# A change to a kernel

A Trainium2 kernel in raw Bass. Each change is traced through the code before it is run; then its result is given, and at the end why.

## The inputs

From the reference program:

~~~python
kernel_name = 'mk_sandwich_d1_jaxref_r4_fa1a62'
~~~

The reference program's inputs, by name, type and shape:

~~~text
L0_attn_x: float32 [32, 512, 256]
L0_attn_Wq: float32 [256, 256]
L0_attn_Wk: float32 [256, 256]
L0_attn_Wv: float32 [256, 256]
L0_attn_Wo: float32 [256, 256]
L0_attn_W_down_kv: float32 [256, 64]
L0_attn_W_up_k: float32 [64, 256]
L0_attn_W_up_v: float32 [64, 256]
L0_ffn_weight: float32 [256, 256]
~~~

## The kernel

This version passes the check below. Parts that the changes do not touch are left out, as marked.

~~~python
from contextlib import ExitStack
import math
import numpy as np
import concourse.bass as bass
from concourse import mybir
ALU = mybir.AluOpType
ACT = mybir.ActivationFunctionType
AX = mybir.AxisListType
F32 = mybir.dt.float32
F16 = mybir.dt.float16
BF16 = mybir.dt.bfloat16
I32 = mybir.dt.int32
P = 128
# ... lines 14 to 20 left out
class Batch:
    def __init__(self, loop, offset, buffers, half=None, back=None):
        self.loop, self.offset, self.buffers, self.half, self.back = loop, offset, buffers, half, back
        self.rows = slice(0, 4) if half is None else slice(2 * half, 2 * half + 2)
        self.columns = slice(128 * self.rows.start, 128 * self.rows.stop)
        self.tiles = range(self.rows.start, self.rows.stop)
        self.last_part = 1 if half is None else half
        self.number = buffers * loop + offset
        self.slot = offset % buffers
        self.turn = loop + offset // buffers
        self.loads = self.number + (2 if buffers == 1 else 0)
        self.made = self.number + (1 if buffers == 1 else 0)
    def other(self, distance):
        return Batch(self.loop, self.offset + distance, self.buffers)
    @property
    def done(self):
# ... lines 37 to 43 stand in the diff
    **dict.fromkeys(("xT", "lat", "q", "k", "v", "q_split", "k_split"), "pre"),
# ... lines 45 to 51 stand in the diff
STEPS = 32
TENSOR_STEPS = {
    1: [("z", 0, 0), ("z", 1, 0), ("pv_end", 3, 0)], 3: [("xT", 0, 0), ("pv_end", 3, 1)], 5: [("xT", 1, 0), ("pv_end", 3, 2)],
# ... lines 55 to 66 stand in the diff
    8: [("heads_end", 3)], 10: [("lat", 0), ("q_split", 0), ("z_moments",)],
    15: [("x1_low", 0), ("x1_low", 1), ("k_split", 0), ("den_invert",), ("k_split", 1)], 17: [("v", 0)],
    18: [("heads", 0), ("act_scales",)], 20: [("v", 1), ("x_stats",), ("x_moments",), ("q_split", 1)], 25: [("heads", 1)],
    26: [("quantize",)], 27: [("y", 0)], 28: [("y", 1), ("y_stats",), ("y_moments",), ("heads", 2)],
# ... lines 71 to 89 stand in the diff
    ("x1_moments", 2, None), ("z_stats", 3, None), ("den_invert", 1, None), ("z_moments", 3, None), ("x1_low", 2, None, 0),
    ("x1_low", 2, None, 1), ("act_scales", 2, None), ("quantize", 2, None), ("y", 1, None, 0), ("y_stats", 1, 0), ("y_moments", 1, 0),
    ("y", 1, None, 1), ("y_stats", 1, 1), ("x1_make", 1, 0), ("y_moments", 1, 1), ("z", 2, None, 0), ("x1_stats", 1, 0),
    ("x1_moments", 1, 0), ("z", 2, None, 1), ("x1_make", 1, 1), ("x1_stats", 1, 1), ("x1_moments", 1, 1), ("z_stats", 2, None),
    ("z_moments", 2, None), ("x1_low", 1, 0, 0), ("x1_low", 1, 1, 1), ("act_scales", 1, 0), ("act_scales", 1, 1), ("quantize", 1, 0),
    ("quantize", 1, 1), ("z", 1, None, 0), ("z_stats", 1, 0), ("z_moments", 1, 0), ("z", 1, None, 1), ("z_stats", 1, 1),
    ("z_moments", 1, 1),
]
POOL_CLOSING = [
    ("x1_apply", 2, None), ("rstd4", 3, None), ("add_out", 3, None), ("heads_normalize", 1, 0), ("heads_normalize", 1, 1),
    ("rstd2", 1, 0), ("rstd2", 1, 1), ("x1_apply", 1, 0), ("x1_apply", 1, 1), ("rstd4", 2, None), ("add_out", 2, None), ("rstd4", 1, 0),
    ("rstd4", 1, 1), ("add_out", 1, 0), ("add_out", 1, 1),
# ... lines 102 to 108 stand in the diff
    table, age = {}, [0, 0, 0]
    for n, (stage, part, _) in enumerate(ORDER_ALL, 1):
        if (stage, part) in table:
            continue
        if stage in ("k", "v"):
# ... lines 114 to 117 left out
            table[stage, part] = age.index(min(age))
            age[table[stage, part]] = n
    return table
BANK = bank_table()
# ... lines 122 to 128 stand in the diff
CLOSING_BANKS = 7
CLOSING_BANK = closing_banks()
# ... lines 131 to 137 stand in the diff
OFF_UNITS = (
    ((0, RISE, 1, 3, 0), (1, FALL, 0, 1, 384)),
    ((1, RISE, 2, 2, 0), (2, FALL, 0, 2, 256)),
# ... lines 141 to 161 left out
):
    B, S, D = x.shape
    LAT = W_down.shape[1]
    H = 16
    HD = D // H
    DC = D // P
    T = S // P
# ... lines 169 to 178 left out
    with ExitStack() as ctx:
        def sb(name, shape, dt=F32):
            return ctx.enter_context(nc.sbuf_tensor(name, shape, dt))
        def sem(name):
            return ctx.enter_context(nc.semaphore(name))
        scores_ps = ctx.enter_context(nc.psum_tensor("scores_ps", [P, 4, S], F32))
        heads_ps = ctx.enter_context(nc.psum_tensor("heads_ps", [P, S], F32))
        misc_ps = ctx.enter_context(nc.psum_tensor("misc_ps", [P, 3, S], F32))
        def tokens(bank):
            return whole(bank).rearrange("p (t n) -> p t n", t=2)
        def whole(bank):
            return misc_ps[:, bank, :] if bank < 3 else scores_ps[:, bank - 3, :]
# ... lines 191 to 198 stand in the diff
            at = (tile - ver) * P
            return ver, slice(at, at + tiles * P)
        wq = sb("wq", [P, DC, D])
# ... lines 202 to 207 left out
        ident_bf = sb("ident_bf", [P, P], BF16)
# ... lines 209 to 215 left out
        zero = sb("zero", [P, 1])
# ... lines 217 to 221 left out
        xT = sb("xT", [P, DC, S])
# ... lines 223 to 245 left out
        q_int = x1_hl[:, 0].rearrange("p c n -> p (c n)").bitcast(BF16).rearrange("p (t n) -> p t n", t=T)
        q_intT = x1_hl[:, 1].rearrange("p c n -> p (c n)").bitcast(BF16).rearrange("p (c n) -> p c n", c=DC)
# ... lines 248 to 253 left out
                      var_eps=sb(f"ln{n}_var_eps", [P, T]), root=sb(f"ln{n}_root", [P, T]), rstd=sb(f"ln{n}_rstd", [P, T]),
                      neg_mean=sb(f"ln{n}_neg_mean", [P, T]), shift=sb(f"ln{n}_shift", [P, T]))
              for n in (1, 2, 3, 4)}
        q_dram = nc.dram_tensor("q_scratch", [DC, P, 2, SPAN], F16, kind="Internal").ap()
        k_dram = nc.dram_tensor("k_scratch", [DC, P, 2, SPAN], F16, kind="Internal").ap()
        den_dram = nc.dram_tensor("den_scratch", [2, 4, HQ, S], F32, kind="Internal").ap()
        SPREADS = 6
        q_flat = q_rep[:].rearrange("p a v n -> p (a v n)").bitcast(F32)
        k_flat = k_rep[:].rearrange("p a v n -> p (a v n)").bitcast(F32)
        q_full, q_head = q_flat[:, 0:DC * S].rearrange("p (c n) -> p c n", c=DC), q_flat[:, DC * S:(DC + 1) * S]
        k_full, k_head = k_flat[:, 0:DC * S].rearrange("p (c n) -> p c n", c=DC), k_flat[:, DC * S:(DC + 1) * S]
        row_max = absmax
# ... lines 266 to 284 left out
        tern_o = weight_in(q_int)
# ... lines 286 to 298 left out
        first_loaded, second_loaded, rest_loaded, constants = map(sem, ("first_loaded", "second_loaded", "rest_loaded", "constants"))
        ffn_loaded = sem("ffn_loaded")
        setup_dve, setup_pe, setup_act = map(sem, ("setup_dve", "setup_pe", "setup_act"))
        x_loaded = sem("x_loaded")
        res_loaded, out_stored = sem("res_loaded"), sem("out_stored")
        ln_stats, ln_moments, ln_eps_added, ln_rstd, ln_ready = (
            {n: sem(f"ln{n}_{what}") for n in ln} for what in ("stats_done", "moments_done", "eps_added", "rstd_done", "ready"))
        in_psum = {s: sem(f"{s}_in_psum") for s in PARTS}
        taken = {s: sem(f"{s}_taken") for s in PARTS}
        def part_count(stage, b, part):
# ... lines 309 to 314 stand in the diff
            "z_var_scaled", "z_rstd", "z_shift", "square_ready", "ws_steps", "g_max_raw"))
        den_ready, heads_compacted = sem("den_ready"), sem("heads_compacted")
        q_stored, k_stored = [sem("q_stored0"), sem("q_stored1")], [sem("k_stored0"), sem("k_stored1")]
        rep_spread = [sem("rep_spread0"), sem("rep_spread1")]
        scores_ready, diag_decayed, off_probs, diag_probs, pv_done, heads_taken = map(sem, (
            "scores_ready", "diag_decayed", "off_probs", "diag_probs", "pv_done", "heads_taken"))
        den_gathered, den_inverted, den_returned, den_spread_done, heads_ready = map(sem, (
            "den_gathered", "den_inverted", "den_returned", "den_spread_done", "heads_ready"))
        g_copied, g_scored, g_clamped, g_decayed, g_max, g_probs, g_turned, g_probsT, g_pv, g_taken = map(sem, (
# ... lines 324 to 337 left out
        def run_pipeline(eng, iteration, enter_loop=None):
            def one(i):
                iteration(0, i, {group: 0 <= i + distance < B for group, distance in DISTANCE_OF.items()})
# ... lines 341 to 343 left out
            with eng.Fori(0, (B - 6) // 2) as loop:
# ... lines 345 to 348 left out
            for i in range(B - 2, B):
                one(i)
        def closing(back, half=None):
            return Batch(0, B - back, 2, half, back)
        @block.sync
        def _(sp):
# ... lines 355 to 369 left out
            for dst, src in first:
                sp.dma_start(dst, src).then_inc(first_loaded, 16)
            sp.wait_ge(first_loaded, 16 * FIRST)
            for dst, src in second:
                sp.dma_start(dst, src).then_inc(second_loaded, 16)
            for dst, src in rest:
                sp.dma_start(dst, src).then_inc(rest_loaded, 16)
            def gather_den(b, heads_done, opened=0):
                sp.wait_ge(heads_done, opened + count(HQ, b, HQ))
                for g in range(4):
                    row = W32 * g + HD
                    sp.dma_start(den_dram[0, :, g], heads[row:row + 1, :, :]).then_inc(den_gathered, 16)
            def pack_den(b):
                sp.wait_ge(den_gathered, count(64, b, 64))
                packed = den_dram[0].rearrange("a g (s c) -> (a g s) c", s=8)
                sp.dma_start(den_packed[:], packed).then_inc(den_ready, 16)
            def compact(b, half, heads_done, opened=0):
                sp.wait_ge(heads_done, opened + count(HQ, b, 2 * (half + 1)))
                for g in range(4):
                    row = 64 * half + HD * g
                    sp.dma_start(heads_c[row:row + HD], heads[W32 * g:W32 * g + HD, 2 * half:2 * half + 2, :])\
                        .then_inc(heads_compacted, 16)
            def return_den(b):
                sp.wait_ge(den_inverted, b.number + 1)
                packed = den_dram[1].rearrange("a g (s c) -> (a g s) c", s=8)
                sp.dma_start(packed, den_inv[:]).then_inc(den_returned, 16)
            def spread_den(b):
                sp.wait_ge(den_returned, count(16, b, 16))
                for half in range(2):
                    for g in range(4):
                        row = 64 * half + HD * g
                        src = den_dram[1, 2 * half:2 * half + 2, g].unsqueeze(0).to_broadcast([HD, 2, S])
                        sp.dma_start(den_spread[row:row + HD], src).then_inc(den_spread_done, 16)
# ... lines 403 to 408 stand in the diff
            def store_k(b, c):
                sp.wait_ge(split_done, count(len(SPLITS), b, SPLITS.index(("k", c)) + 1))
                sp.dma_start(k_dram[c], k_hl[:, c]).then_inc(k_stored[c], 16)
            def spread(b, c):
                scored = STEPS * (c + 1) // 2
                if not (isinstance(b.number, int) and b.number == 0):
                    sp.wait_ge(scores_ready, count(STEPS, b.other(-1), scored))
                sp.wait_ge(q_stored[c], 16 * (b.number + 1))
# ... lines 417 to 419 left out
                for again in range(2):
                    sp.dma_start(q_rep[again:P:2, mine].rearrange("p a v n -> p a (v n)"), q_rows).then_inc(rep_spread[c], 16)
                sp.wait_ge(k_stored[c], 16 * (b.number + 1))
# ... lines 423 to 429 stand in the diff
                b = Batch(loop, offset, 2)
                for group, step, *part in SYNC_STEPS:
                    if present[group]:
                        if step == "compact" and part[0] == 0 and present["a"]:
                            sp.wait_ge(in_psum["y"], part_count("y", b.other(-1), 1))
                        steps[step](b.other(DISTANCE_OF[group]), *part)
            def opening_batch(b):
                store_q(b, 0)
                store_k(b, 0)
                spread(b, 0)
                store_k(b, 1)
                store_q(b, 1)
            opening_batch(Batch(0, 0, 2))
            def fast_path():
                run_pipeline(sp, iteration)
                for step, back, half, *part in SYNC_CLOSING:
                    steps[step](closing(back, half), *part)
                sp.wait_ge(out_stored, OPEN + 16 * (B + 1))
            def general_path():
                for c in range(DC):
                    sp.wait_ge(q_stored[c], 16)
                    sp.wait_ge(k_stored[c], 16)
                with sp.Fori(0, B) as i:
                    b = Batch(i, 0, 1)
                    gather_den(b, g_taken, OPEN)
                    compact(b, 0, g_taken, OPEN)
                    compact(b, 1, g_taken, OPEN)
# ... lines 457 to 462 stand in the diff
        @block.tensor
        def _(pe):
            mm = nc.tensor.matmul
            holder = [None] * CLOSING_BANKS
            def await_taken(stage, part, b):
                opened = OPEN if stage == "z" else 0
                if not (isinstance(b.number, int) and b.number < 0):
                    pe.wait_ge(taken[stage], opened + part_count(stage, b, part))
            def claim(stage, part, b, bank=None):
                bank = bank_of(stage, part, b) if bank is None else bank
                if holder[bank] is not None and holder[bank] != (stage, part, b):
                    await_taken(*holder[bank])
                holder[bank] = (stage, part, b)
                return bank
            def xT_stage(b, part, piece):
                pe.wait_ge(xn_ready, b.loads + 1)
                bank = claim("xT", part, b)
                for t in range(T):
                    ins = nc.tensor.transpose(misc_ps[:, bank, t * P:(t + 1) * P], xn[:, t, part * P:(part + 1) * P], ident[:])
                ins.then_inc(in_psum["xT"], 1)
            def lat_stage(b, part, piece):
                bank = claim("lat", part, b)
                pe.wait_ge(taken["xT"], part_count("xT", b, 1))
                for c in range(DC):
                    for half in range(2):
                        ins = mm(misc_ps[LAT * half:LAT * (half + 1), bank, 0:S // 2], w_lat[:, c, :],
                                 xT[:, c, half * S // 2:(half + 1) * S // 2], start=(c == 0), stop=(c == DC - 1))
                ins.then_inc(in_psum["lat"], 1)
            def q_stage(b, part, piece):
                if piece == 0:
                    claim("q", part, b)
                    pe.wait_ge(taken["xT"], part_count("xT", b, 1))
                ins = mm(misc_ps[:, BANK["q", part], :], wq[:, piece, part * P:(part + 1) * P], xT[:, piece, :],
                         start=(piece == 0), stop=(piece == DC - 1))
                if piece == DC - 1:
                    ins.then_inc(in_psum["q"], 1)
            def k_stage(b, part, piece):
                bank = claim("k", part, b)
                claim("k", part, b, bank + 1)
                pe.wait_ge(taken["lat"], part_count("lat", b, 0))
                for half in range(2):
                    rows = slice(LAT * half, LAT * (half + 1))
                    ins = mm(misc_ps[:, bank + half, (1 - half) * S // 2:(2 - half) * S // 2], w_up_k[rows, part * P:(part + 1) * P],
                             latT[rows, :], start=True, stop=True)
                ins.then_inc(in_psum["k"], 1)
            def v_stage(b, part, piece):
                bank = claim("v", 0, b)
                claim("v", 1, b, bank + 1)
                pe.wait_ge(taken["lat"], part_count("lat", b, 0))
                for n in range(2):
                    for half in range(2):
                        rows = slice(LAT * half, LAT * (half + 1))
                        ins = mm(tokens(bank + half)[:, n, :], latT[rows, n * P:(n + 1) * P], w_up_v[rows, :], start=True, stop=True)
                        if n == 1:
                            ins.then_inc(in_psum["v"], 1)
            def y_stage(b, part, piece):
                if piece == 0:
                    pe.wait_ge(heads_ready, b.done)
                    claim("y", part, b)
                t = 2 * part + piece
                for c in range(DC):
                    ins = mm(tokens(bank_of("y", part, b))[:, piece, :], heads_c[:, c, t * P:(t + 1) * P], wo[:, c, :],
                             start=(c == 0), stop=(c == DC - 1))
                if piece == 1:
                    ins.then_inc(in_psum["y"], 1)
            def x1T_stage(b, part, piece):
                pe.wait_ge(x1n_ready, b.done)
                bank = claim("x1T", part, b)
                if b.half is not None:
                    for t in b.tiles:
                        for c in range(DC):
                            ins = nc.tensor.transpose(tokens(bank)[:, c, (t % 2) * P:(t % 2 + 1) * P], x1n[:, t, c * P:(c + 1) * P], ident[:])
                    ins.then_inc(in_psum["x1T"], 1)
                    return
                for t in range(T):
                    ins = nc.tensor.transpose(whole(bank)[:, t * P:(t + 1) * P], x1n[:, t, part * P:(part + 1) * P], ident[:])
                ins.then_inc(in_psum["x1T"], 1)
            def xh_stage(b, part, piece):
                bank = claim("xh", part, b)
                pe.wait_ge(taken["x1T"], part_count("x1T", b, b.last_part))
                for n in range(2):
                    t = 2 * part + n
                    for c in range(DC):
                        for hl in range(2):
# ... lines 547 to 562 stand in the diff
                        ins = mm(tokens(bank)[:, n, :], q_intT[:, c, t * P:(t + 1) * P], ternary[:, c, :],
                                 start=(c == 0), stop=(c == DC - 1))
                ins.then_inc(in_psum["z"], 1)
            def emptied(b, h):
# ... lines 567 to 571 left out
            def scores(b, h, first):
# ... lines 573 to 582 left out
                for kt, kv, qv, qt, n, at in blocks:
                    for par in range(2):
                        rows = slice(64 * par, 64 * par + 64)
                        kv_, k_cols = columns(kv, kt)
                        qv_, q_cols = columns(qv, qt, n)
                        ins = mm(scores_ps[:, place + par, at:at + n * P], k_rep[rows, pair, kv_, k_cols],
                                 q_rep[rows, pair, qv_, q_cols], start=True, stop=True)
                ins.then_inc(scores_ready, 1)
            def pv(b, quad, kt):
                if kt == 0:
                    pe.wait_ge(diag_probs, count(HQ, b, quad + 1))
                    if quad == 0:
                        pe.wait_ge(taken["v"], part_count("v", b, 1))
                    if not (isinstance(b.number, int) and b.number == 0 and quad == 0):
                        pe.wait_ge(heads_taken, count(HQ, b, quad))
                for g in range(4):
                    at = (4 * quad + g) * VDIM
                    ins = mm(heads_ps[W32 * g:W32 * (g + 1), :], v_sb[:, b.slot, kt, at:at + W32],
# ... lines 601 to 607 stand in the diff
                for h in range(STEPS):
                    if own:
                        if h == 0:
                            pe.wait_ge(rep_spread[0], 16 * SPREADS * (b.number + 1))
                        if h == STEPS // 2:
                            pe.wait_ge(rep_spread[1], 16 * SPREADS * (b.number + 1))
                        scores(b, h, not post_a)
                    for stage, part, piece in TENSOR_STEPS.get(h, []):
                        if present[GROUP[stage]]:
                            stages[stage](b.other(DISTANCE[stage]), part, piece)
            def enter_loop(loop, b):
                for held in holder[:3]:
                    await_taken(*held)
                for stage, part, _ in ORDER_ALL:
                    before = b.other(DISTANCE[stage] - 1)
                    holder[BANK[stage, part]] = (stage, part, before)
                    if stage == "k":
                        holder[BANK[stage, part] + 1] = (stage, part, before)
                    if stage == "v":
                        holder[BANK[stage, part] + 1] = (stage, 1, before)
# ... lines 628 to 654 left out
            def turn_ternary():
                pe.wait_ge(rest_loaded, 16 * REST)
                pe.wait_ge(setup_dve, 3)
                for oc in range(DC):
                    for ic in range(DC):
                        nc.tensor.transpose(scores_ps[:, 0, :].bitcast(BF16).rearrange("p (c n) -> p c n", c=DC)[:, ic, oc * P:(oc + 1) * P],
                                            tern_o[:, oc, ic * P:(ic + 1) * P], ident_bf[:])
# ... lines 662 to 664 left out
            def opening_batch(b):
# ... lines 666 to 670 left out
                for piece in range(2):
                    q_stage(b, 0, piece)
# ... lines 673 to 680 left out
                for piece in range(2):
                    q_stage(b, 1, piece)
# ... lines 683 to 685 left out
            def fast_path():
                run_pipeline(pe, iteration, enter_loop)
                for stage, back, half, part, piece in TENSOR_CLOSING:
                    stages[stage](closing(back, half), part, piece)
            def general_path():
                for stage, parts in PARTS.items():
                    if GROUP[stage] == "pre":
                        pe.wait_ge(taken[stage], parts)
                with pe.Fori(0, B) as i:
                    b = Batch(i, 0, 1)
                    pe.wait_ge(taken["z"], OPEN + 2 * b.number)
                    holder[:] = [None] * CLOSING_BANKS
                    for stage, part, piece in GENERAL_ORDER["before"]:
                        stages[stage](b, part, piece)
# ... lines 700 to 720 left out
                    for stage, part, piece in GENERAL_ORDER["after"]:
                        stages[stage](b, part, piece)
            both_paths(pe, fast_path, general_path)
        @block.scalar
        def _(act):
            def x1T_take(b, part):
                act.wait_ge(in_psum["x1T"], part_count("x1T", b, part))
                if b.half is not None:
                    nc.scalar.activation(x1_hl[:, 0, :, b.columns], tokens(bank_of("x1T", part, b)), ACT.Copy).then_inc(x1_high, 1)
                    return
                nc.scalar.activation(x1_hl[:, 0, part, :], whole(bank_of("x1T", part, b)), ACT.Copy).then_inc(x1_high, 1)
            def load_x(b, part):
                if not (isinstance(b.number, int) and b.number == 0):
                    act.wait_ge(xn_ready, b.number)
                nc.scalar.dma_start(x_in[:], x_tok[b.number]).then_inc(x_loaded, 16)
            def load_res(b, part):
                if not (isinstance(b.number, int) and b.number == 0):
                    act.wait_ge(x1_ready, b.number)
                nc.scalar.dma_start(x_res[:], x_tok[b.number]).then_inc(res_loaded, 16)
            def round_x(b, t):
                if t == b.rows.start:
                    act.wait_ge(inv_ready, b.done)
                    if b.buffers == 2 and not (isinstance(b.number, int) and b.number == 0):
                        act.wait_ge(ffn_normed, b.number)
                ins = nc.scalar.activation(ffn[:, t, :], tokens(bank_of("xh", t // 2, b))[:, t % 2, :], ACT.Identity, bias=magic[:],
# ... lines 746 to 755 stand in the diff
                act.wait_ge(scores_ready, count(STEPS, b, h + 1))
                if two == 0 and unit == 1 and not (first and quad < 2):
                    act.wait_ge(pv_done, count(SLOTS, b, T * (quad - 1)))
# ... lines 759 to 767 left out
            def iteration(loop, offset, present):
                b = Batch(loop, offset, 2)
                own, post_a = present["own"], present["a"]
                for h in range(STEPS):
                    for stage, part in SCALAR_STEPS.get(h, []):
                        if present[GROUP[stage]]:
                            takes[stage](b.other(DISTANCE[stage]), part)
                    if own and h % 4:
                        off_exp(b, h, not post_a)
                    if own and h % 8 == 7:
                        diag_exp(b, h // 8)
            def opening_batch(b):
                load_x(b, 0)
# ... lines 781 to 785 left out
                load_x(b.other(1), 0)
# ... lines 787 to 791 left out
            def fast_path():
                run_pipeline(act, iteration)
                for stage, back, half, part in SCALAR_CLOSING:
                    takes[stage](closing(back, half), part)
            def general_path():
                with act.Fori(0, B) as i:
                    b = Batch(i, 0, 1)
                    act.wait_ge(out_stored, OPEN + 16 * b.number)
                    act.wait_ge(rep_spread[0], 16 * SPREADS)
                    act.wait_ge(xn_ready, b.loads)
                    nc.scalar.dma_start(x_in[:], x_tok[b.number]).then_inc(x_loaded, 16)
                    nc.scalar.dma_start(x_res[:], x_tok[b.number]).then_inc(res_loaded, 16)
                    for stage, part, piece in GENERAL_ORDER["before"]:
                        if piece == 0 and stage == "q":
                            act.wait_ge(in_psum["q"], part_count("q", b, part))
                            nc.scalar.activation(q_full[:, part, :], misc_ps[:, BANK["q", part], :], ACT.Copy, scale=1.0 / 16)\
                                .then_inc(taken["q"], 1)
                        elif piece == 0 and stage == "k":
                            act.wait_ge(in_psum["k"], part_count("k", b, part))
                            nc.scalar.activation(k_full[:, part, :], k_tokens(part), ACT.Copy).then_inc(taken["k"], 1)
                    with act.Fori(0, HQ) as a:
                        quad = HQ * i + a
                        for g in range(4):
                            head = 4 * quad + g
                            act.wait_ge(g_max, head + 1)
                            for t in range(T):
                                ins = nc.scalar.activation(gen_probs[:, t, :], raw[:, t, :], ACT.Exp,
                                                           bias=neg_max[:, t:t + 1], scale=16 * K_GAIN)
# ... lines 820 to 826 stand in the diff
        @block.gpsimd
        def _(pool):
            pool.wait_ge(constants, 1)
            def rstd(n, b):
                m = ln[n]
                done = b.loads + 1 if n == 1 else b.done
                rows, width = b.rows, b.rows.stop - b.rows.start
                mean, var = m["moments"][:, rows, 0], m["moments"][:, rows, 1]
                pool.wait_ge(ln_moments[n], done)
                nc.gpsimd.tensor_tensor(m["neg_mean"][:, rows], zero[:].to_broadcast([P, width]), mean, ALU.subtract)
                if n == 4:
                    nc.gpsimd.tensor_tensor(m["var"][:, rows], var, xscale_sq[:, rows], ALU.mult).then_inc(z_var_scaled, 1)
                    pool.wait_ge(z_var_scaled, done)
                nc.gpsimd.tensor_tensor(m["var_eps"][:, rows], m["var"][:, rows] if n == 4 else var, eps[:, rows], ALU.add).then_inc(ln_eps_added[n], 1)
                pool.wait_ge(ln_eps_added[n], done)
                root = (m["root"] if n == 4 else m["rstd"])[:, rows]
                nc.gpsimd.tensor_tensor(root, m["var_eps"][:, rows], minus_half[:, rows], ALU.pow).then_inc(ln_rstd[n], 1)
                pool.wait_ge(ln_rstd[n], done)
                if n == 1 and not (isinstance(b.number, int) and b.number == 0):
                    pool.wait_ge(taken["xT"], part_count("xT", b.other(-1), 1))
                if n == 4:
                    nc.gpsimd.tensor_tensor(m["rstd"][:, rows], root, xscale[:, rows], ALU.mult).then_inc(z_rstd, 1)
                    pool.wait_ge(z_rstd, done)
                    nc.gpsimd.tensor_tensor(m["var_eps"][:, rows], m["neg_mean"][:, rows], m["rstd"][:, rows], ALU.mult).then_inc(z_shift, 1)
                    pool.wait_ge(z_shift, done)
                    nc.gpsimd.tensor_tensor(m["shift"][:, rows], m["var_eps"][:, rows], y_shift[:, b.slot, rows], ALU.add).then_inc(ln_ready[n], 1)
                else:
                    shift = y_shift[:, b.slot, rows] if n == 2 else m["shift"][:, rows]
                    nc.gpsimd.tensor_tensor(shift, m["neg_mean"][:, rows], m["rstd"][:, rows], ALU.mult).then_inc(ln_ready[n], 1)
# ... lines 856 to 862 left out
            def x1_apply(b):
                m = ln[3]
                rstd(3, b)
                for t in b.tiles:
# ... lines 867 to 875 left out
            def heads_normalize(b):
                pool.wait_ge(heads_compacted, count(128, b, 128))
                pool.wait_ge(den_spread_done, count(128, b, 128))
                nc.gpsimd.tensor_tensor(heads_c[:, :, b.columns], heads_c[:, :, b.columns], den_spread[:, :, b.columns], ALU.mult).then_inc(heads_ready, 1)
            def add_out(b):
                m = ln[4]
                pool.wait_ge(ln_ready[4], b.done)
                if not (isinstance(b.number, int) and b.number == 0):
                    pool.wait_ge(out_stored, OPEN + count(16, b, 0))
                nc.gpsimd.tensor_tensor(gate[:], zero[:], zero[:], ALU.add)
                for t in b.tiles:
# ... lines 887 to 889 left out
                pool.wait_ge(ffn_normed, b.done)
                nc.gpsimd.tensor_tensor(out_sb[:, b.rows], out_sb[:, b.rows], x1[:, b.slot, b.rows], ALU.add).then_inc(out_ready, 1)
            steps = {"rstd2": lambda b: rstd(2, b), "rstd4": lambda b: rstd(4, b), "heads_normalize": heads_normalize, "add_out": add_out,
                     "x_apply": x_apply, "x1_apply": x1_apply}
            def iteration(loop, offset, present):
                b = Batch(loop, offset, 2)
                for step in POOL_STEPS:
                    if isinstance(step, tuple):
                        if present["pre"]:
                            split(b.other(1), *step)
                    elif present[GROUP[step]]:
                        steps[step](b.other(DISTANCE[step]))
# ... lines 902 to 908 left out
            def fast_path():
                run_pipeline(pool, iteration)
                for step, back, half in POOL_CLOSING:
                    steps[step](closing(back, half))
# ... lines 913 to 919 left out
        def _(dve):
# ... lines 921 to 934 left out
            def ln_moments_of(n, b):
                dve.wait_ge(ln_stats[n], b.loads + 1 if n == 1 else b.done)
# ... lines 937 to 945 left out
            def xT_take(b, part):
                dve.wait_ge(in_psum["xT"], part_count("xT", b, part))
                v.tensor_copy(xT[:, part, :], misc_ps[:, BANK["xT", part], :]).then_inc(taken["xT"], 1)
            def lat_take(b, part):
                dve.wait_ge(in_psum["lat"], part_count("lat", b, 0))
                v.tensor_copy(latT[:], misc_ps[:, BANK["lat", part], 0:S // 2]).then_inc(taken["lat"], 1)
            def v_take(b, part):
                dve.wait_ge(in_psum["v"], part_count("v", b, part))
# ... lines 954 to 957 left out
                ins.then_inc(taken["v"], 1)
            def y_take(b, part):
                dve.wait_ge(in_psum["y"], part_count("y", b, part))
                v.tensor_copy(y_sb[:, 2 * part:2 * part + 2, :], tokens(bank_of("y", part, b))).then_inc(taken["y"], 1)
# ... lines 962 to 967 left out
            def weigh(b, name, part):
                at = SPLITS.index((name, part))
                dve.wait_ge(in_psum[name], part_count(name, b, part))
                if not (isinstance(b.number, int) and b.number == 0 and at < 2):
                    dve.wait_ge(split_done, count(len(SPLITS), b, at - 1))
                bank = misc_ps[:, BANK["q", part], :] if name == "q" else k_tokens(part)
# ... lines 974 to 977 left out
                ins.then_inc(taken[name], 1)
                dve.wait_ge(taken[name], part_count(name, b, part))
                if not (isinstance(b.number, int) and b.number == 0):
                    dve.wait_ge(rep_spread[part], 16 * SPREADS * b.number)
# ... lines 982 to 986 left out
            def y_stats(b):
                dve.wait_ge(taken["y"], part_count("y", b, b.last_part))
# ... lines 989 to 991 left out
            def x1_make(b):
                dve.wait_ge(ln_ready[2], b.done)
                dve.wait_ge(res_loaded, count(16, b, 16))
                if b.buffers == 2 and not (isinstance(b.number, int) and b.number < 2):
                    dve.wait_ge(out_ready, b.number - 1)
# ... lines 997 to 1000 left out
            def x1_stats(b):
                dve.wait_ge(x1_ready, b.done)
# ... lines 1003 to 1005 left out
            def x1_low(b, part):
                dve.wait_ge(x1_high, part_count("x1T", b, part))
                if b.half is not None:
                    v.tensor_tensor(x1_hl[:, 1, :, b.columns], tokens(bank_of("x1T", part, b)), x1_hl[:, 0, :, b.columns], ALU.subtract)\
                        .then_inc(taken["x1T"], 1)
                    return
                v.tensor_tensor(x1_hl[:, 1, part, :], whole(bank_of("x1T", part, b)), x1_hl[:, 0, part, :], ALU.subtract)\
                    .then_inc(taken["x1T"], 1)
            def act_scales(b):
                for part in range(2) if b.half is None else (b.half,):
                    dve.wait_ge(in_psum["xh"], part_count("xh", b, part))
                    ins = v.tensor_reduce(absmax[:, 2 * part:2 * part + 2], tokens(bank_of("xh", part, b)), AX.X, ALU.max,
                                          apply_absolute_value=True)
                ins.then_inc(absmax_ready, 1)
                dve.wait_ge(absmax_ready, b.done)
                if not (isinstance(b.number, int) and b.number == 0):
                    dve.wait_ge(ln_ready[4], b.number)
                v.tensor_scalar(xscale[:, b.rows], absmax[:, b.rows], 1.0 / QMAX, float(np.float32(SCALE_FLOOR) * np.float32(1.0 / QMAX)), ALU.mult, ALU.max)\
                    .then_inc(xscale_ready, 1)
                dve.wait_ge(xscale_ready, b.done)
                v.reciprocal(xscale_inv[:, b.rows], xscale[:, b.rows]).then_inc(inv_ready, 1)
                v.tensor_tensor(xscale_sq[:, b.rows], xscale[:, b.rows], xscale[:, b.rows], ALU.mult).then_inc(square_ready, 1)
            def quantize(b):
                dve.wait_ge(taken["xh"], part_count("xh", b, b.last_part))
                v.tensor_scalar(q_int[:, b.rows], ffn[:, b.rows], MAGIC, QMAX, ALU.subtract, ALU.min).then_inc(qint_ready, 1)
            def z_take(b, part):
                dve.wait_ge(in_psum["z"], part_count("z", b, part))
                v.tensor_tensor(ffn[:, 2 * part:2 * part + 2, :], tokens(bank_of("z", part, b)), wscale_rows[:].unsqueeze(1).to_broadcast([P, 2, D]),
                                ALU.mult).then_inc(taken["z"], 1)
            def z_stats(b):
                dve.wait_ge(taken["z"], OPEN + part_count("z", b, b.last_part))
# ... lines 1037 to 1039 left out
            steps = {"x_stats": x_stats, "x_moments": x_moments, "xT": xT_take, "lat": lat_take, "v": v_take, "y": y_take,
# ... lines 1041 to 1052 left out
            def iteration(loop, offset, present):
                b = Batch(loop, offset, 2)
                own, post_a = present["own"], present["a"]
# ... lines 1056 to 1142 left out
            def general_path():
                with dve.Fori(0, B) as i:
# ... lines 1145 to 1152 left out
                    with dve.Fori(0, HQ) as a:
                        quad = HQ * i + a
                        chunk = a // 2
                        dve.wait_ge(taken["v"], part_count("v", b, 1))
# ... lines 1157 to 1230 left out
~~~

## The check

Each version is built for the chip and then run in the instruction-level simulator with its race detector on. The run must end, and the outputs must be finite and agree with the reference within bounds. A version can fail by a data race, a semaphore race, a deadlock, NaN or inf, wrong values, a read of memory that it has not written, or a refusal by the build. The simulator fills memory that was never written with NaN and refuses most reads of bytes that still belong to an earlier tile. The race detector takes semaphore waits and drains, with what follows from them, as order. Queue order serves between TensorE's matmuls and transposes, except in the row-tile case below; on another engine it does not order a compute instruction's write after an earlier compute instruction's read, whatever the distance. It also counts as data races, when nothing orders them, two engines on one PSUM bank and 32-partition quadrant, reads included; two matmuls from different row tiles of one tiling mode into one bank and quadrant; and two Pool instructions in which different Q7 cores both read or both write the same 16 partitions, the cores being counted from each operand's start partition. A wait on an engine's compute instruction covers its earlier compute instructions. Most reads of SBUF or PSUM bytes last written under another tensor's name are refused, padding included.

## Change 1, to the kernel above

~~~diff
--- before.py
+++ after.py
@@ -37,7 +37,7 @@
         return self.number + 2 if self.half == 1 else self.number + 1
 def count(per_batch, batch, done):
     return per_batch * batch.number + done
-PARTS = {"xT": 2, "x1T": 2, "lat": 1, "xh": 2, "q": 2, "k": 2, "qintT": 1, "y": 2, "z": 2, "v": 2}
+PARTS = {"xT": 2, "x1T": 2, "lat": 1, "xh": 2, "q": 2, "k": 2, "y": 2, "z": 2, "v": 2}
 DISTANCE_OF = {"load": 2, "pre": 1, "own": 0, "a": -1, "b": -2, "c": -3}
 GROUP = {
     **dict.fromkeys(("load_x", "x_stats", "x_moments", "x_apply"), "load"),
@@ -45,7 +45,7 @@
     **dict.fromkeys(("heads", "pv"), "own"),
     **dict.fromkeys(("pv_end", "heads_end", "load_res", "den_invert", "heads_normalize", "y", "y_stats", "y_moments", "rstd2"), "a"),
     **dict.fromkeys(("x1_make", "x1_stats", "x1_moments", "rstd3", "x1_apply", "x1T", "x1_low", "xh", "act_scales",
-                     "round_x", "quantize", "qintT"), "b"),
+                     "round_x", "quantize", "turn_q"), "b"),
     **dict.fromkeys(("z", "z_stats", "z_moments", "rstd4", "add_out"), "c"),
 }
 DISTANCE = {stage: DISTANCE_OF[group] for stage, group in GROUP.items()}
@@ -55,12 +55,12 @@
     7: [("pv_end", 3, 3), ("lat", 0, 0)], 9: [("q", 0, 0), ("q", 0, 1)], 11: [("pv", 0, 0), ("x1T", 0, 0)],
     13: [("x1T", 1, 0), ("pv", 0, 1)], 15: [("k", 0, 0), ("pv", 0, 2), ("k", 1, 0), ("pv", 0, 3)], 17: [("v", 0, 0), ("xh", 0, 0)],
     19: [("xh", 1, 0), ("pv", 1, 0)], 21: [("pv", 1, 1), ("pv", 1, 2)], 23: [("q", 1, 0), ("q", 1, 1), ("pv", 1, 3)],
-    25: [("y", 0, 0), ("y", 0, 1)], 27: [("pv", 2, 0), ("qintT", 0, 0)], 29: [("y", 1, 0), ("y", 1, 1)],
+    25: [("y", 0, 0), ("y", 0, 1)], 27: [("pv", 2, 0)], 29: [("y", 1, 0), ("y", 1, 1)],
     31: [("pv", 2, 1), ("pv", 2, 2), ("pv", 2, 3)],
 }
 SCALAR_STEPS = {
     4: [("load_res", 0)], 12: [("x1T", 0)], 14: [("x1T", 1)], 15: [("load_x", 0)], 21: [("round_x", 0)],
-    22: [("round_x", 1), ("round_x", 2), ("round_x", 3)], 30: [("qintT", 0)],
+    22: [("round_x", 1), ("round_x", 2), ("round_x", 3)],
 }
 VECTOR_STEPS = {
     1: [("z", 0), ("z", 1), ("x1_make",)], 2: [("xT", 0)], 5: [("x1_stats",), ("xT", 1), ("x1_moments",), ("z_stats",)],
@@ -71,19 +71,19 @@
 }
 POOL_STEPS = ["x1_apply", ("q", 0), "rstd4", "add_out", ("k", 0), "heads_normalize", ("k", 1), "x_apply", ("q", 1), "rstd2"]
 SYNC_STEPS = [("own", "spread", 1), ("a", "gather_den"), ("a", "pack_den"), ("pre", "store_q", 0), ("a", "compact", 1),
-              ("a", "return_den"), ("a", "spread_den"), ("pre", "store_k", 0), ("pre", "spread", 0), ("own", "compact", 0),
+              ("a", "return_den"), ("a", "spread_den"), ("pre", "store_k", 0), ("pre", "spread", 0), ("b", "turn_q"), ("own", "compact", 0),
               ("pre", "store_q", 1), ("pre", "store_k", 1), ("c", "store_out")]
 TENSOR_CLOSING = [
     ("z", 3, None, 0, 0), ("pv_end", 1, None, 3, 0), ("pv_end", 1, None, 3, 1), ("pv_end", 1, None, 3, 2), ("pv_end", 1, None, 3, 3),
     ("z", 3, None, 1, 0), ("x1T", 2, None, 0, 0), ("x1T", 2, None, 1, 0), ("xh", 2, None, 0, 0), ("xh", 2, None, 1, 0),
-    ("y", 1, 0, 0, 0), ("y", 1, 0, 0, 1), ("y", 1, 1, 1, 0), ("y", 1, 1, 1, 1), ("qintT", 2, None, 0, 0), ("z", 2, None, 0, 0),
-    ("z", 2, None, 1, 0), ("x1T", 1, 0, 0, 0), ("x1T", 1, 1, 1, 0), ("xh", 1, 0, 0, 0), ("xh", 1, 1, 1, 0), ("qintT", 1, 0, 0, 0),
-    ("z", 1, 0, 0, 0), ("qintT", 1, 1, 0, 0), ("z", 1, 1, 1, 0),
+    ("y", 1, 0, 0, 0), ("y", 1, 0, 0, 1), ("y", 1, 1, 1, 0), ("y", 1, 1, 1, 1), ("z", 2, None, 0, 0),
+    ("z", 2, None, 1, 0), ("x1T", 1, 0, 0, 0), ("x1T", 1, 1, 1, 0), ("xh", 1, 0, 0, 0), ("xh", 1, 1, 1, 0),
+    ("z", 1, 0, 0, 0), ("z", 1, 1, 1, 0),
 ]
 SCALAR_CLOSING = [
     ("x1T", 2, None, 0), ("load_res", 1, None, 0), ("x1T", 2, None, 1), ("round_x", 2, None, 0), ("round_x", 2, None, 1),
-    ("round_x", 2, None, 2), ("round_x", 2, None, 3), ("qintT", 2, None, 0), ("x1T", 1, 0, 0), ("x1T", 1, 1, 1), ("round_x", 1, 0, 0),
-    ("round_x", 1, 0, 1), ("round_x", 1, 1, 2), ("round_x", 1, 1, 3), ("qintT", 1, 0, 0), ("qintT", 1, 1, 0),
+    ("round_x", 2, None, 2), ("round_x", 2, None, 3), ("x1T", 1, 0, 0), ("x1T", 1, 1, 1), ("round_x", 1, 0, 0),
+    ("round_x", 1, 0, 1), ("round_x", 1, 1, 2), ("round_x", 1, 1, 3),
 ]
 VECTOR_CLOSING = [
     ("z", 3, None, 0), ("heads_end", 1, None, 3), ("x1_make", 2, None), ("z", 3, None, 1), ("x1_stats", 2, None),
@@ -102,7 +102,7 @@
 ]
 SYNC_CLOSING = [
     ("gather_den", 1, None), ("pack_den", 1, None), ("return_den", 1, None), ("compact", 1, None, 1), ("spread_den", 1, None),
-    ("store_out", 3, None), ("store_out", 2, None), ("store_out", 1, 0), ("store_out", 1, 1),
+    ("store_out", 3, None), ("turn_q", 2, None), ("turn_q", 1, 0), ("turn_q", 1, 1), ("store_out", 2, None), ("store_out", 1, 0), ("store_out", 1, 1),
 ]
 ORDER_ALL = [step for h in sorted(TENSOR_STEPS) for step in TENSOR_STEPS[h] if step[0] in PARTS]
 def bank_table():
@@ -122,7 +122,7 @@
 def closing_banks():
     table = {}
     for stage, back, half, part, _ in TENSOR_CLOSING:
-        key = stage, (half or 0) if stage == "qintT" else part, back
+        key = stage, part, back
         if stage in PARTS and key not in table:
             table[key] = len(table) % CLOSING_BANKS
     return table
@@ -131,7 +131,7 @@
 def bank_of(stage, part, b):
     return BANK[stage, part] if b.back is None else CLOSING_BANK[stage, part, b.back]
 GENERAL_ORDER = {when: [step for name in names for step in ORDER_ALL if step[0] == name]
-                 for when, names in (("before", ("xT", "lat", "q", "k", "v")), ("after", ("y", "x1T", "xh", "qintT", "z")))}
+                 for when, names in (("before", ("xT", "lat", "q", "k", "v")), ("after", ("y", "x1T", "xh", "z")))}
 RATE = 0.01 * 0.01
 RISE, FALL = 0, 1
 EDGE = 384
@@ -191,8 +191,6 @@
         def k_tokens(part):
             at = BANK["k", part] * S + S // 2
             return misc_ps[:].rearrange("p a n -> p (a n)")[:, at:at + S]
-        def turned_bf16(bank):
-            return whole(bank).bitcast(BF16).rearrange("p (c n) -> p c n", c=DC)
         def decay_of(tile):
             return decay[:, (T - 1 - tile) * P:(T - 1 - tile) * P + S]
         def columns(ver, tile, tiles=1):
@@ -309,6 +307,7 @@
             return PARTS[stage] * (b.made if GROUP[stage] == "pre" else b.number) + part + 1
         xn_ready, high_done, split_done, x1_high, x1_ready, x1n_ready = map(sem, (
             "xn_ready", "high_done", "split_done", "x1_high", "x1_ready", "x1n_ready"))
+        q_turned = sem("q_turned")
         absmax_ready, xscale_ready, inv_ready, qint_ready, ffn_normed, out_ready = map(sem, (
             "absmax_ready", "xscale_ready", "inv_ready", "qint_ready", "ffn_normed", "out_ready"))
         z_var_scaled, z_rstd, z_shift, square_ready, ws_steps, g_max_raw = map(sem, (
@@ -403,6 +402,11 @@
             def store_out(b):
                 sp.wait_ge(out_ready, b.done)
                 sp.dma_start(out_tok[b.number][:, b.rows], out_sb[:, b.rows]).then_inc(out_stored, 16)
+            def turn_q(b):
+                sp.wait_ge(qint_ready, b.done)
+                for t in b.tiles:
+                    for c in range(DC):
+                        sp.dma_start_transpose(q_intT[:, c, t * P:(t + 1) * P], q_int[:, t, c * P:(c + 1) * P]).then_inc(q_turned, 16)
             def store_q(b, c):
                 sp.wait_ge(split_done, count(len(SPLITS), b, SPLITS.index(("q", c)) + 1))
                 sp.dma_start(q_dram[c], q_hl[:, c]).then_inc(q_stored[c], 16)
@@ -423,7 +427,7 @@
                 for again in range(2):
                     for hl in range(2):
                         sp.dma_start(k_rep[2 * again + hl:P:4, mine].rearrange("p a v n -> p a (v n)"), k_rows[hl]).then_inc(rep_spread[c], 16)
-            steps = {"spread": spread, "store_q": store_q, "store_k": store_k, "store_out": store_out, "pack_den": pack_den,
+            steps = {"spread": spread, "store_q": store_q, "store_k": store_k, "store_out": store_out, "turn_q": turn_q, "pack_den": pack_den,
                      "return_den": return_den, "spread_den": spread_den,
                      "gather_den": lambda b: gather_den(b, heads_taken), "compact": lambda b, half: compact(b, half, heads_taken)}
             def iteration(loop, offset, present):
@@ -457,6 +461,7 @@
                     pack_den(b)
                     return_den(b)
                     spread_den(b)
+                    turn_q(b)
                     store_out(b)
                 sp.wait_ge(out_stored, OPEN + 16 * B)
             both_paths(sp, fast_path, general_path)
@@ -547,16 +552,9 @@
                             ins = mm(tokens(bank)[:, n, :], x1_hl[:, hl, c, t * P:(t + 1) * P], hadamard[:, c, :],
                                      start=(c == 0 and hl == 0), stop=(c == DC - 1 and hl == 1))
                 ins.then_inc(in_psum["xh"], 1)
-            def qintT_stage(b, part, piece):
-                pe.wait_ge(qint_ready, b.done)
-                bank = claim("qintT", b.half or 0, b)
-                for t in b.tiles:
-                    for c in range(DC):
-                        ins = nc.tensor.transpose(turned_bf16(bank)[:, c, t * P:(t + 1) * P], q_int[:, t, c * P:(c + 1) * P], ident_bf[:])
-                ins.then_inc(in_psum["qintT"], 1)
             def z_stage(b, part, piece):
                 bank = claim("z", part, b)
-                pe.wait_ge(taken["qintT"], part_count("qintT", b, b.half or 0))
+                pe.wait_ge(q_turned, 16 * T * DC * b.number + 16 * DC * b.rows.stop)
                 for n in range(2):
                     t = 2 * part + n
                     for c in range(DC):
@@ -601,7 +599,7 @@
                              probs[:, quad % 2, g, kt, :], start=(kt == 0), stop=(kt == T - 1))
                 ins.then_inc(pv_done, 1)
             stages = {"xT": xT_stage, "lat": lat_stage, "q": q_stage, "k": k_stage, "v": v_stage, "y": y_stage,
-                      "x1T": x1T_stage, "xh": xh_stage, "qintT": qintT_stage, "z": z_stage, "pv": pv, "pv_end": pv}
+                      "x1T": x1T_stage, "xh": xh_stage, "z": z_stage, "pv": pv, "pv_end": pv}
             def iteration(loop, offset, present):
                 b = Batch(loop, offset, 2)
                 own, post_a = present["own"], present["a"]
@@ -746,10 +744,7 @@
                                            scale=xscale_inv[:, t:t + 1])
                 if t % 2:
                     ins.then_inc(taken["xh"], 1)
-            def qintT_take(b, part):
-                act.wait_ge(in_psum["qintT"], part_count("qintT", b, b.half or 0))
-                nc.scalar.activation(q_intT[:, :, b.columns], turned_bf16(bank_of("qintT", b.half or 0, b))[:, :, b.columns], ACT.Copy).then_inc(taken["qintT"], 1)
-            takes = {"round_x": round_x, "qintT": qintT_take, "x1T": x1T_take, "load_x": load_x, "load_res": load_res}
+            takes = {"round_x": round_x, "x1T": x1T_take, "load_x": load_x, "load_res": load_res}
             def off_exp(b, h, first):
                 pair, unit = divmod(h, 4)
                 quad, two = divmod(pair, 2)
@@ -820,7 +815,7 @@
                             ins.then_inc(g_probs, 1)
                         act.wait_ge(g_pv, OPEN + 4 * quad + 4)
                         nc.scalar.activation(heads[:, a, :], heads_ps[:], ACT.Copy).then_inc(g_taken, 1)
-                    for step, parts in (("x1T", 2), ("round_x", T), ("qintT", 1)):
+                    for step, parts in (("x1T", 2), ("round_x", T)):
                         for part in range(parts):
                             takes[step](b, part)
             both_paths(act, fast_path, general_path)
~~~

### Trace

1. Hunks in order.
- `PARTS`, `GROUP`: "qintT" leaves; "turn_q" joins group b (distance -2).
- `TENSOR_STEPS`, `SCALAR_STEPS`: qintT leaves steps 27 and 30.
- `SYNC_STEPS`: turn_q goes between spread 0 and own compact 0.
- Closing lists: qintT leaves PE and ACT; SP gets turn_q for back 2, then back 1 halves 0 and 1.
- `closing_banks`, `GENERAL_ORDER`: the key becomes `stage, part, back`; qintT leaves.
- `turned_bf16` leaves; semaphore `q_turned` is added.
- `turn_q`: SP DMA transposes, q_int (x1_hl[:, 0]) to q_intT (x1_hl[:, 1]), +16 each; also in the general path.
- PE qintT stage and ACT take leave; z now waits on `q_turned`.

2. Operand legality. `sp.dma_start_transpose(q_intT[:, c, t * P:(t + 1) * P], q_int[:, t, c * P:(c + 1) * P])` moves 128 x 128 BF16, SBUF to SBUF, from SP. The Trainium skill (DMA: Bandwidth & Descriptors) asks for an HWDGE issuer, 2-byte dtype, partitions a multiple of 16, SBUF destination and 32-byte alignment. Tile offsets are multiples of 256 bytes from the view's start; the base allocation is not printed. The removed PE transpose produced the same mapping: feature c*128+p on partition p, token t*128+n along free. The values are unchanged. No other transposing DMA stream is printed.

3. Is q_intT free when the DMA writes it? Its bytes are the low part of x1_hl, read by the xh matmuls. `turn_q` waits `qint_ready`; quantize waits `taken["xh"]`; round_x waits `inv_ready`; act_scales waits `in_psum["xh"]`. The matmuls are complete by then, so this closes.

4. Can the next batch overwrite q_int while a DMA still reads it? The old protection was the PE transpose preceding x1T. Now iteration i+1 has PE z for batch i-2 at step 1, waiting for the full `q_turned`, then x1T for batch i-1 at step 11. ACT's copy waits `in_psum["x1T"]`, which covers the earlier PE wait, hence the DMAs. DVE x1_low follows `x1_high`, so the z reads of q_intT are also complete. Closed in the steady pipeline. In closing, z(2) precedes x1T(1, halves), which closes likewise.

5. Counts. T=4, DC=2: eight DMAs, 128 per batch. Batch 0 waits 0+16*2*4=128; batch 1 waits 256; the middle batch n waits 128n+128; batch B-2 waits 128(B-1). Does any full-batch wait mix with a later batch's increments? turn_q of batch n+1 needs quantize n+1, hence xh n+1, which PE issues after z n and its wait. Closed for whole batches. The general path waits the same full totals; its turn_q sits after spread_den and before store_out, and z no longer needs anything from ACT.

6. Steady SP deadlock? In iteration i, turn_q waits quantize at DVE step 26. SP has already issued spread 1, gather/pack/return/spread_den, compact 1 and spread 0. The scores through h=31 need `rep_spread[1]`, from spread 1 at the head; y at 25 needs compact 1 and spread_den, also earlier. Own compact 0, after turn_q, waits y part 1 at PE step 29 anyway. Store_q 1 and store_k 1 serve the next iteration. No backward edge appears.

7. Closing SP order: store_out(3), turn_q(2), turn_q(1,0), turn_q(1,1), store_out(2). Does quantize(1) need store_out(2)? round_x(1) needs `ffn_normed` from add_out(2), which waits for out_stored of the batch before, store_out(3), already issued. x1_make(1) needs out_ready >= B-2, from add_out(3). No cycle.

8. Banks. Removing qintT only affects the selection for y part 1 in the main table, because it stood after y 0 in ORDER_ALL. `claim` waits on the recorded holder, and all holders are taken before step 29 or independently of y 1. Closing sequence by insertion: z0-3:0, z1-3:1, x1T-2:2,3, xh-2:4,5, y-1:6,0, z-2:1,2, x1T-1:3,4, xh-1:5,6, z-1:0,1. Bank 0 for z(1,0) was held by y 1, bank 1 for z(1,1) by z0-2; claim awaits both. Closed.

9. Layout in halves. Quantize(1,0) writes q_int elements 0..511, which is x1_hl[:, 0, 0, 0:512], including columns xh half 1 reads. VECTOR_CLOSING has act_scales(1,1) before quantize(1,0), and it waits in_psum xh part 1. Closed. turn_q half 0 writes columns 0:256 and reads rows 0,1; quantize(1,1) writes rows 2,3. Disjoint.

10. The half counts. With n=B-1, z(1,0) waits `16 * T * DC * b.number + 16 * DC * b.rows.stop` = 128n+64; z(1,1) waits 128n+128. SP issues four DMAs for half 0 after qint_ready >= n+1, then waits only qint_ready >= n+2 and issues four more on the same semaphore. Does anything hold half 1's DMAs until half 0's have landed, or until PE has passed 128n+64? quantize(1,1) waits `taken["xh"]` part 1, from round_x tiles 2 and 3. These follow xh(1,1), which PE issues before z(1,0). DVE runs quantize(1,1) directly after quantize(1,0), with no wait on `q_turned` or z. So nothing does.

11. Consequence: all eight DMAs can be in flight while PE waits for 64 of their 128 increments. The Trainium skill (same page) says completion is not FIFO per issuing engine, and that two DMAs in flight sharing a semaphore can let an intermediate count pass before the earlier one lands. Thus 128n+64 can be met by a mixture of half 0 and half 1 increments. Can SP queue order close this? The same page denies it. The other split transfers use separate semaphores (`q_stored[c]`, `rep_spread[c]`) or await full totals (`heads_compacted` at 128), so no printed line provides cover.

12. Ranking: the only fault found is the wait of z(1,0) on `q_turned` in the closing sequence. The possible early read of q_intT follows from that same ambiguous wait, so the semaphore race is met first. Steady-state data order, banks and progress close. The forecast is a semaphore-race report; the residual doubt is whether the detector credits same-queue DMA increments with order.

Verdict before the run: it fails with a semaphore race (chance of passing: 14 in 100).

### Result

The version failed with a semaphore race.

~~~text
SemaphoreRace: PE (I-3997) waits for semaphore $155 q_turned >= 4032, which can be met by SP (I-699) (incremented it to 3984), SP (I-700) (incremented it to 4000), SP (I-701) (incremented it to 4016), SP (I-702) (incremented it to 4032) and also by SP (I-700) (incremented it to 4000), SP (I-701) (incremented it to 4016), SP (I-702) (incremented it to 4032), SP (I-704) (incremented it to 4048): on hardware the wait may pass after either.
~~~

## Trying a fix

Steps 10 and 11 found it: PE (I-3997), `z` half 0 of batch 31, waits for 4032 = 128*31+64 on `q_turned`; SP (I-704), half 1's first transpose, can replace (I-699). Half 1 must be issued after half 0 lands; an SP wait supplies that without another semaphore.

~~~diff
--- before.py
+++ after.py
@@ -405,4 +405,6 @@
             def turn_q(b):
                 sp.wait_ge(qint_ready, b.done)
+                if b.half == 1:
+                    sp.wait_ge(q_turned, 16 * T * DC * b.number + 16 * DC * b.rows.start)
                 for t in b.tiles:
                     for c in range(DC):
~~~

For half 1 `b.rows.start` is 2, so SP waits for 4032, exactly the total of all earlier transposes. The later increments then follow those that PE counts, and a mixture is impossible. The new wait needs only DMAs already issued, so it adds no cycle. The remaining risk is a second fault, such as a data race around the halves, hidden until now; the traced buffer orders make that unlikely. Chance of passing: 87 in 100.

The patched version passed the check.

The run confirms that the half-1 wait on `q_turned` removes the report and brings no deadlock; the patched version was not run on a chip. The patch cures the fault: the four transposes of half 1 are issued only once those of half 0 have landed. It gives up the overlap of the two halves' transposes in the closing sequence, and `store_out(2)`, later on SP, also stands behind that wait. No other printed partial wait on `q_turned` needs mending.

## Why change 1 failed

The Trainium skill's DMA: Bandwidth & Descriptors decides the case: a DMA's completion is not FIFO per issuing engine, so a later DMA's increments can fill an earlier one's count. Before the change, ACT raised `taken["qintT"]` by one per half, in its own instruction order, after PE's transposes had raised `in_psum["qintT"]`.

By that page a chip can be harmed: z could read tiles 0 and 1 of `q_intT` before they land (not run).

The trace in hindsight. The forecast was right and reached the real cause. Step 10 decided it, and step 11 drew the mixture of increments from it. The counts of step 5 and the closing banks of step 8 recount correctly. The result settles the doubt in step 12: issue from SP's one queue did not order the increments of these DMAs for the detector. One remark in step 5 is false: in the general path z still needs ACT, because `turn_q` waits for quantize, and quantize waits for `taken["xh"]`, which ACT's `round_x` raises. The forecast does not rest on it. Step 2 left the base alignment open because the allocation is not printed; step 8 gave the main-table selection only briefly, with part of `bank_table` left out.

To carry over. When several DMAs share one semaphore, as where they replace a compute handoff, check every wait for a partial total: later DMAs on that semaphore must not be issued until the partial total is reached, or they need a semaphore of their own, or the wait must await the full total instead. Look especially at a closing sequence that splits a batch into halves.
